# A change to a kernel

A Trainium2 kernel in raw Bass. Each change is traced through the code before it is run; then its result is given, and at the end why.

## The inputs

From the reference program:

~~~python
kernel_name = 'mk_flamingo_gated_d4_seqx_r8_aca9c9'
~~~

The reference program's inputs, by name, type and shape:

~~~text
x: float32 [16, 128, 128]
ctx_768: float32 [16, 77, 96]
g_xattn: float32 [4]
g_ffn: float32 [4]
L0_xattn_wq: float32 [128, 128]
L0_xattn_bq: float32 [128]
L0_xattn_wk: float32 [96, 128]
L0_xattn_bk: float32 [128]
L0_xattn_wv: float32 [96, 128]
L0_xattn_bv: float32 [128]
L0_xattn_wo: float32 [128, 128]
L0_xattn_bo: float32 [128]
L0_ffn_uzman_embeddings: float32 [8, 128]
L0_ffn_W1: float32 [8, 128, 512]
L0_ffn_b1: float32 [8, 512]
L0_ffn_W2: float32 [8, 512, 128]
L0_ffn_b2: float32 [8, 128]
L0_ffn_onbellek_durumu: float32 [8]
L1_xattn_Wq: float32 [128, 1024]
L1_xattn_Wk: float32 [96, 1024]
L1_xattn_Wv: float32 [96, 1024]
L1_xattn_Wo: float32 [1024, 128]
L1_xattn_bo: float32 [128]
L1_ffn_gate_w: float32 [128, 8]
L1_ffn_gate_b: float32 [8]
L1_ffn_expert_w: float32 [8, 128, 128]
L1_ffn_expert_b: float32 [8, 128]
L2_xattn_Wq: float32 [128, 128]
L2_xattn_bq: float32 [128]
L2_xattn_Wk: float32 [96, 128]
L2_xattn_bk: float32 [128]
L2_xattn_Wv: float32 [96, 128]
L2_xattn_bv: float32 [128]
L2_ffn_rms_w: float32 [128]
L2_ffn_gate_w: float32 [8, 128]
L2_ffn_W1: float32 [8, 128, 512]
L2_ffn_b1: float32 [8, 512]
L2_ffn_W2: float32 [8, 512, 128]
L2_ffn_b2: float32 [8, 128]
L3_xattn_Wq: float32 [128, 128]
L3_xattn_bq: float32 [128]
L3_xattn_Wk: float32 [96, 128]
L3_xattn_bk: float32 [128]
L3_xattn_Wv: float32 [96, 128]
L3_xattn_bv: float32 [128]
L3_xattn_Wo: float32 [128, 128]
L3_xattn_bo: float32 [128]
L3_ffn_W_fc: float32 [512, 128]
L3_ffn_ln_w: float32 [512]
L3_ffn_ln_b: float32 [512]
L3_ffn_W_proj: float32 [128, 512]
~~~

## The kernel

This version passes the check below. Parts that the changes do not touch are left out, as marked.

~~~python
from contextlib import ExitStack
import concourse.bass as bass
import numpy as np
from concourse import mybir
F32 = mybir.dt.float32
F32R = mybir.dt.float32r
U32 = mybir.dt.uint32
I32 = mybir.dt.int32
ALU = mybir.AluOpType
ACT = mybir.ActivationFunctionType
AX = mybir.AxisListType
P = 128
B = 16
# ... lines 14 to 18 left out
NG = B // GB
# ... lines 20 to 22 left out
HG = 4
# ... lines 24 to 37 left out
C_MASK = 128
C_PAD = C_MASK + HG
C_UP = C_PAD + P
# ... lines 41 to 50 left out
NCONST = C_IOTA + 32
def constants():
    c = np.zeros((P, NCONST), np.float32)
    c[:, C_ID:C_ID + P] = np.eye(P)
    for j in range(HG):
        c[:, C_MASK + j] = (np.arange(P) % 32) // D8 == j
        c[:, C_PAD + 32 * j + D8 * j:C_PAD + 32 * j + D8 * j + D8] = 1
# ... lines 58 to 70 left out
def build(nc, a, out):
    ctx = ExitStack()
    with ctx:
# ... lines 74 to 77 left out
        ps = ctx.enter_context(nc.psum_tensor("banks", [P, 8, 512], F32))
# ... lines 79 to 90 left out
        const = place("const", [P, NCONST])
        x = place("x", [P, B, D])
# ... lines 93 to 98 left out
        chi = place("chi", [P, B, SP], F32R)
        clo = place("clo", [P, B, SP], F32R)
# ... lines 101 to 107 left out
        idn = const[:, C_ID:C_ID + P]
# ... lines 109 to 145 left out
        pT = [place(f"pT{i}", [P, 4, 512], F32, lregion) for i in range(2)]
# ... lines 147 to 151 left out
        ctok = nc.alloc_sbuf_tensor_at("ctok", [SK, B, DC], F32, offset=wregion[0])
# ... lines 153 to 206 left out
        rr8 = place("rr8", [P, P], F32, s)
        oT8 = place("oT8", [P, P], F32, s)
        s = [sa, s[1]]
        oT = place("oT", [P, C1, P], F32, s)
# ... lines 211 to 219 left out
        ld = sems("loaded", "const", "x", "xrest", "ctx", "gate", "a", "r", "l1raw", "b", "l3")
        su = sems("setup", "zero", "rows", "hi", "lo", "tanh", "pe", "scratch", "plink", "vlink", "blank")
        fr = sems("front", "var", "rstd", "shift", "xn", "xt", "hi", "lo")
        h8 = sems("heads8", "w", "pads", "kst", "qst", "kmm", "khi", "klo", "kin", "kbd", "qmm", "qhi", "qlo", "qin", "vmm", "v",
                  "s", "max", "nt", "nq", "st", "exp", "o", "oT", "y", "x", "b")
# ... lines 225 to 228 left out
        h64 = sems("heads64", "qmm", "kmm", "vmm", "q", "k", "v", "s", "sub", "exp", "rden",
                   "prob", "t", "pT", "o", "oT", "y", "x")
# ... lines 231 to 241 left out
        def done(kind):
            return {"h8": (h8.x, B), "ff": (mo.x, 2), "h64": (h64.x, B), "mx": (mx.x, NG),
# ... lines 244 to 275 left out
        class Link:
            def __init__(self, eng, s_):
                self.eng, self.sem, self.n = eng, s_, 0
            def mark(self, ins):
                self.n += 1
                ins.then_inc(self.sem, 1)
            def wait(self, back=0):
                assert self.n > back
                self.eng.wait_ge(self.sem, self.n - back)
            def link(self, ins):
                self.mark(ins)
                self.wait()
        @block.sync
        def _(sp):
# ... lines 290 to 323 left out
            def experts(run):
# ... lines 325 to 340 left out
                if run == 0:
                    sp.wait_ge(h8.st, 4 * (B - GB))
# ... lines 343 to 385 left out
            sp.dma_start(const[:, :], a["const"]).then_inc(ld.const, 16)
# ... lines 387 to 393 left out
            sp.dma_start(x[:, GB:B, :], xd[:, GB:B, :]).then_inc(ld.xrest, 16)
# ... lines 395 to 456 left out
        def _(pool):
            def rsqrt_front(n):
# ... lines 459 to 463 left out
                pool.tensor_tensor(rstd[:, :], vv[:, :], const[:, C_HALF:C_HALF + GB], ALU.pow).then_inc(fr.rstd, 1)
# ... lines 465 to 471 left out
            def keys(run, b):
                g, T = b // GB, b + B * run
# ... lines 474 to 478 left out
                m = const[0:96, C_MASK:C_MASK + HG].unsqueeze(1).unsqueeze(3).to_broadcast([96, HG, HG, SP])
                pool.tensor_tensor(kbd[b % NB8][0:96, :, :, :].bitcast(F32R), kb, m, ALU.mult).then_inc(h8.kbd, 1)
            def token_roots(hh):
                pool.wait_ge(mo.var, hh + 1)
                pool.tensor_tensor(rstd8[:, :], vv8[:, :], const[:, C_HALF:C_HALF + HT], ALU.pow).then_inc(mo.rstd, 1)
            def length_roots(hh):
                pool.wait_ge(mo.nn, hh + 1)
                pool.tensor_tensor(rs[:, 1, :], rs[:, 0, :], const[:, C_PLUS:C_PLUS + HT], ALU.pow).then_inc(mo.rn, 1)
# ... lines 487 to 490 left out
            def heads8(run, phase):
                rows = a_raw[:, 4 * P:5 * P]
                for b in range(B):
                    if b + 2 < B:
# ... lines 495 to 503 left out
                    if run == 0 and b == 4:
                        pool.wait_ge(mo.w_ss, 1)
                        pool.tensor_tensor(emb_s[:, 1:2], emb_s[:, 0:1], const[0:E, C_PLUS:C_PLUS + 1], ALU.pow)\
# ... lines 507 to 538 left out
            pool.wait_ge(ld.const, 16)
# ... lines 540 to 620 left out
            for i in range(2):
                pool.memset(pT[i][:, :, :], 0.0)
            scratch8()
            collect(2)
            rsqrt_front(6 * NG)
            rsqrt_front(6 * NG + 1)
            keys(1, 0)
            keys(1, 1)
            collect(3)
            heads8(1, 6)
            for g in range(NG):
                if g < NG - 2:
                    rsqrt_front(g + 7 * NG + 2)
                pool.wait_ge(fr.xn, upto(g + 7 * NG))
                if g == 0:
                    pool.wait_ge(tn.w, 5)
                xt = x[:, GB * g:GB * g + GB, :]
                pool.tensor_tensor(xt, xt, cb[:, :].unsqueeze(1).to_broadcast([P, GB, D]), ALU.add).then_inc(tn.cb, 1)
                pool.wait_ge(tn.var, g + 1)
                pool.tensor_tensor(tv[:, 3, :], tv[:, 2, :], const[:, C_HALF:C_HALF + GB], ALU.pow).then_inc(tn.rstd, 1)
        @block.scalar
        def _(act):
            def copy(o_, i_, **kw):
                return act.activation(o_, i_, ACT.Copy, **kw)
            def scaled(gn, n):
                act.wait_ge(fr.shift, shifts(n))
                for t in range(GB):
                    ins = act.activation(xn[:, t, :], x[:, gn * GB + t, :], ACT.Identity, bias=mb[:, t:t + 1],
                                         scale=rstd[:, t:t + 1])
                ins.then_inc(fr.xn, 1)
            def front(n):
                if n in DROPPED:
                    return
                act.wait_ge(fr.xt, upto(n))
                if n in PLAIN:
                    copy(xT[n % 2], ps[:, 7, :]).then_inc(fr.lo, 1)
                else:
                    copy(xhi[:, :], ps[:, 7, :]).then_inc(fr.hi, 1)
            def attend(hs, G, scale, outputs, own_values):
                def exps(i, units):
                    for u in units:
                        act.wait_ge(hs.sub, 4 * (4 * G + i) + u + 1)
                        e_ = sh[i % 2][:, u, :, :].rearrange("p h t -> p (h t)")
                        act.activation(e_, e_, ACT.Exp, scale=scale).then_inc(hs.exp, 1)
                for i in range(GB + 2):
                    if i >= 2:
                        outputs(G, i - 2)
                    if i < GB:
                        exps(i, (0, 1))
                    if i == 0:
                        own_values(G, 0)
                        if G == 0:
                            front(2 * NG + 1)
                    if 1 <= i <= GB:
                        for u in range(4):
                            act.wait_ge(hs.t, 4 * (4 * G + i - 1) + u + 1)
                            copy(prob[0:SK, u, :], ps[0:SK, 2 + u, :]).then_inc(hs.pT, 1)
                    if i < GB:
                        exps(i, (2, 3))
                    if i == 0:
                        own_values(G, 1)
            def key_hi(run, g):
                act.wait_ge(h8.kmm, g + NG * run + 1)
                if g + NG * run >= 2:
                    act.wait_ge(h8.kst, 16 * (g + NG * run - 1))
                copy(kc[:, g % 2, 0, :], ps[:, 2 + g % 2, 0:GB * SP]).then_inc(h8.khi, 1)
            def pick_rows(run, first=0, last=NB8):
                act.wait_ge(h8.pads, 16 * (run + 1))
                for i in range(first, last):
                    ins = copy(kbd[i][96:P, :, :, :].rearrange("p u j t -> p (u j t)").bitcast(F32R),
                               k[1][96:P, :, :, :].rearrange("p u b t -> p (u b t)"))
                if last == NB8:
                    ins.then_inc(su.rows, 1)
            def heads8(run, phase):
                bq = a_raw[:, 5 * P:5 * P + 1]
                def query_hi(g):
                    G = g + NG * run
                    act.wait_ge(h8.qmm, G + 1)
                    if G:
                        act.wait_ge(h8.qin, 16 * 3 * G)
                    act.activation(qc[:, 0, :], ps[:, 7, :], ACT.Identity, bias=bq).then_inc(h8.qhi, 1)
                def own_values(g, bank):
                    G = g + NG * run
                    act.wait_ge(h8.vmm, G + 1)
# ... lines 705 to 711 stand in the diff
                        ins = copy(blocks, ps[0:SK, bank, b * P:b * P + P].rearrange("p (u j d) -> p u j d", u=4, j=HG))
                    ins.then_inc(h8.v, 1)
                def exps(b, units):
                    T = b + B * run
                    for u in units:
                        act.wait_ge(h8.st, 4 * T + u + 1)
# ... lines 718 to 724 stand in the diff
                    act.wait_ge(h8.nt, b + B * run + 1)
                    copy(q[b // GB % 2][96:P, :, b % GB, :].bitcast(F32R), ps[96:P, 6, 0:P].unsqueeze(1).to_broadcast([32, HG, P]))\
                        .then_inc(h8.nq, 1)
                if run == 0:
                    key_hi(0, 0)
                    pick_rows(0, 0, 1)
                query_hi(0)
                if run == 0:
                    for g in range(1, NG):
                        context(g)
                    pick_rows(0, 1)
                own_values(0, 0)
                for g in range(2 if run else 1, NG):
                    key_hi(run, g)
                    if run == 0 and g == 1:
                        scaled(1, 1)
                if run == 0:
                    act.wait_ge(ld.gate, 32)
                    act.activation(tg[:, :, :], tg[:, :, :], ACT.Tanh).then_inc(su.tanh, 1)
                front(NG * phase + 1)
                shift(0)
                for b in range(B):
                    g = b // GB
                    exps(b, (0, 1))
                    if b % GB == 3 and g < NG - 1 and NG * phase + g + 2 in ON_ACT:
                        scaled((g + 2) % NG, NG * phase + g + 2)
                    if b % GB == 0 and g < NG - 1:
                        query_hi(g + 1)
                    exps(b, (2, 3))
                    if b + 1 < B:
                        shift(b + 1)
                    if b % GB == 2 and g < NG - 1:
                        own_values(g + 1, 7)
                    if b % GB == 3 and g < NG - 1:
                        front(NG * phase + g + 2)
                    if run == 0 and b in (11, 12):
                        turned(0, b - 11)
                    if run == 0 and b == 15:
                        tanh(0)
            def turned(hh, a_):
                if hh and a_ == 0:
                    act.wait_ge(mo.r, hh)
                act.wait_ge(mo.turn, 2 * hh + a_ + 1)
                if hh >= 2:
                    copy(xT8[:, a_, :], ps[:, routed(hh)[a_], :], scale=rmsw[:, 0:1]).then_inc(mo.xT, 1)
                else:
                    copy(xT8[:, a_, :], ps[:, routed(hh)[a_], :]).then_inc(mo.xT, 1)
            def tanh(hh):
                act.wait_ge(mo.d, hh + 1)
                t_ = (rt[:, 3, :, :], rt[:, 2, :, :]) if hh >= 2 else (rs[:, 9, :], rs[:, 8, :])
                act.activation(t_[0], t_[1], ACT.Tanh, scale=0.5).then_inc(mo.tanh, 1)
            def experts(run, func):
                def hidden(T):
                    act.wait_ge(mo.h, T + 1)
                    act.wait_ge(wup_in[T % NW], 16 * (T // NW + 1))
                    if T >= 3:
                        act.wait_ge(mo.o, T - 2)
                    for c in range(NC_HID):
                        ins = act.activation(hT[T % 3][:, c, :], ps[:, T % 2, c * P:c * P + P], func,
                                             bias=wup[T % NW][:, HID + c:HID + c + 1])
                    ins.then_inc(mo.act, 1)
                if run:
                    tanh(2)
                turned(2 * run + 1, 0)
                turned(2 * run + 1, 1)
                tanh(2 * run + 1)
                for h in range(2):
                    hh = 2 * run + h
                    for i in range(TILES[run]):
                        hidden(BASE[hh] + i)
                        if hh == 1 and i in (5, 6, 12, 13):
                            j = (5, 6, 12, 13).index(i)
                            act.wait_ge(h64.qmm, j // 2 + 1)
                            copy(folded(0, j), ps[0:DC, 2 + j % 2, :].rearrange("p (c d) -> p c d", c=4)).then_inc(su.hi, 1)
                        if hh == 3 and 4 <= i < 6:
                            key_hi(1, i - 4)
                        if hh == 3 and i == 8:
                            pick_rows(1)
                        if hh == 3 and i == 14:
                            scaled(0, 6 * NG)
# ... lines 805 to 807 left out
            def heads64():
# ... lines 809 to 821 left out
                def outputs(g, b):
                    for half in range(2):
                        act.wait_ge(h64.o, 2 * (4 * g + b) + half + 1)
                        copy(oT[:, 4 * half:4 * half + 4, :].rearrange("p c t -> p (c t)"), ps[:, 6 + half, :])\
                            .then_inc(h64.oT, 1)
# ... lines 827 to 916 left out
        def _(pe):
# ... lines 918 to 931 left out
            def attend(hs, G, scores, own_values, values, project, prepare=None):
                for i in range(GB + 2):
# ... lines 934 to 945 left out
                    if 1 <= i <= GB:
                        for u in range(4):
                            if u == 2 and i >= 2:
                                project(G, i - 2)
                            if u % 2 == 0:
                                pe.wait_ge(hs.prob, 2 * (4 * G + i - 1) + u // 2 + 1)
                            if i >= 2:
                                pe.wait_ge(hs.pT, n - 8 + u + 1)
                            for h_ in range(4):
                                ins = pe.transpose(ps[0:SK, 2 + u, h_ * P:h_ * P + P], sh[(i - 1) % 2][:, u, h_, :], idn)
                            ins.then_inc(hs.t, 1)
                    if i < GB:
                        for u in (2, 3):
                            pe.wait_ge(hs.sub, n + u - 1)
                            scores(G, i, u).then_inc(hs.s, 1)
                    if i == 0:
                        own_values(G, 1)
                    if 1 <= i <= GB:
                        if i >= 2:
                            pe.wait_ge(hs.x, 4 * G + i - 1)
                        values(G, i - 1)
            def keys8(run, g):
                G = NG * run + g
                if g == 0:
                    pe.wait_ge(h8.w, run + 1)
                    if run:
                        pe.wait_ge(mo.xb, 8)
                if g >= 2:
                    pe.wait_ge(h8.klo, G - 1)
                if run == 0:
                    pe.wait_ge(su.lo, g + 1)
                split3(ps[:, 2 + g % 2, 0:GB * SP], tuple(w_[0:K1, 1, :] for w_ in w8),
                       tuple(c_[0:K1, GB * g:GB * g + GB, :].rearrange("p b t -> p (b t)") for c_ in (chi, clo)))\
                    .then_inc(h8.kmm, 1)
            def heads8(run, phase):
                G0, T0 = NG * run, B * run
                def queries(g):
                    pe.wait_ge(fr.lo, upto(g + NG * phase))
                    split3(ps[:, 7, :], tuple(w_[:, 0, :] for w_ in w8), xs).then_inc(h8.qmm, 1)
                def own_values(g, bank):
                    if g:
                        pe.wait_ge(h8.qlo, G0 + g + 1)
                    for b in range(GB):
                        ins = split3(ps[0:SK, bank, b * P:b * P + P],
                                     tuple(c_[0:K1, GB * g + b, 0:SK] for c_ in (chi, clo)),
                                     tuple(w_[0:K1, 2, :] for w_ in w8))
                    ins.then_inc(h8.vmm, 1)
                def next_front(g):
                    if g:
                        pe.wait_ge(h8.v, G0 + g)
                    else:
                        pe.wait_ge(h8.qlo, G0 + 1)
                    front(NG * phase + g + 1)
                def scores(b, pair):
                    T, q_ = T0 + b, q[b // GB % 2]
                    if pair == 0 and b % GB == 0:
                        pe.wait_ge(h8.qin, 16 * 3 * (G0 + b // GB + 1))
                    if pair == 0:
                        pe.wait_ge(h8.kbd, T + 1)
                    if T or pair:
                        pe.wait_ge(h8.max, 2 * T + pair)
                    for i in range(2):
                        ins = pe.matmul(ps[:, i, 0:HG * SP], q_[0:96, 2 * pair + i, b % GB, :].bitcast(F32R),
                                        kbd[b % NB8][0:96, 2 * pair + i, :, :].rearrange("p j t -> p (j t)").bitcast(F32R),
                                        start=True, stop=True)
                    ins.then_inc(h8.s, 1)
                def turn_max(b):
                    T = T0 + b
                    pe.wait_ge(h8.max, 2 * T + 2)
                    if T:
                        pe.wait_ge(h8.nq, T)
                    pe.transpose(ps[:, 6, 0:P], nm8[:, :], idn).then_inc(h8.nt, 1)
                def shifted(b, units):
                    T, q_ = T0 + b, q[b // GB % 2]
                    for u in units:
                        if u == 0:
                            pe.wait_ge(h8.nq, T + 1)
                        if 4 * T + u >= 2:
                            pe.wait_ge(h8.exp, 4 * T + u - 1)
                        for j in range(HG):
                            ins = pe.matmul(ps[0:SK, 2 + u % 2, j * P:j * P + P], kbd[b % NB8][:, u, j, 0:SK].bitcast(F32R),
                                            q_[:, u, b % GB, :].bitcast(F32R), start=True, stop=True)
                        ins.then_inc(h8.st, 1)
# ... lines 1029 to 1042 stand in the diff
                        for j in range(HG):
                            at = (b % GB) * 512 + u * P + 32 * j
                            ins = pe.matmul(ps[32 * j:32 * j + 32, 4 + b % 2, 0:P], vp[b // GB % 2][:, at:at + 32],
                                            pT[b % 2][:, u, j * P:j * P + P], start=(u == 0), stop=(u == 3))
                    ins.then_inc(h8.o, 1)
                def project(b):
                    pe.wait_ge(h8.oT, T0 + b + 1)
                    o_ = ps[:, 4 + b % 2, 2 * P:3 * P]
                    pe.matmul(o_, oT8[:, :], a_raw[:, 3 * P:4 * P], start=True, stop=True).then_inc(h8.y, 1)
                if run == 0:
                    keys8(0, 0)
                queries(0)
                if run == 0:
                    for g in range(1, NG):
                        context(g)
                own_values(0, 0)
                for g in range(2 if run else 1, NG):
                    keys8(run, g)
                next_front(0)
                pe.wait_ge(su.rows, run + 1)
                pe.wait_ge(su.scratch, 3 if run else 1)
                pe.wait_ge(h8.klo, G0 + NG)
                pe.wait_ge(h8.v, G0 + 1)
                scores(0, 0)
                scores(0, 1)
                turn_max(0)
                for b in range(B + 2):
                    g = b // GB
                    if b + 1 < B:
                        scores(b + 1, 0)
                    if b < B:
                        shifted(b, (0, 1))
                    if 1 <= b <= B:
                        sums(b - 1)
                    if b % GB == 0 and g < NG - 1:
                        queries(g + 1)
                    if b >= 2:
                        project(b - 2)
                    if b + 1 < B:
                        scores(b + 1, 1)
                    if b < B:
                        shifted(b, (2, 3))
                    if 1 <= b <= B:
                        values(b - 1)
                    if b + 1 < B:
                        turn_max(b + 1)
                    if b % GB == 2 and g < NG - 1:
                        if run and g == 2:
                            pe.wait_ge(tn.w, 1)
                        if run == 0 and g == 1:
                            pe.wait_ge(mo.w, 1)
                        own_values(g + 1, 7)
                    if b % GB == 3 and g < NG - 1:
                        next_front(g + 1)
                    if run == 0 and b == 5:
                        gate_rows(0)
                    if run == 0 and b in (11, 12):
                        turn(0, b - 11)
                    if run == 0 and b == 13:
                        logits(0)
                    if run == 0 and b == B:
                        ranks(0)
                    if run and b == 9:
                        ternary_scale()
                    if run and b == 13:
                        ternary_means()
                    if run and b == B:
                        pe.wait_ge(tn.w, 2)
                        pe.wait_ge(h8.max, 2 * (T0 + B))
                        hidden3(0)
                        pe.wait_ge(tn.w, 5)
                        front(NG * phase + NG + 1)
            def gate_rows(run):
                n_ = E if run else 2 * E
                if run:
                    pe.wait_ge(ld.r, 16 * 9)
                else:
                    pe.wait_ge(mo.w_ss, 2)
                    pe.wait_ge(h8.qlo, 3)
                for j in range(n_ // E):
                    ins = pe.transpose(ps[:, 6 if run else 7, 8 * j:8 * j + E], emb[2 * run][:, 2 * j, :],
                                       const[0:E, C_ID:C_ID + E])
# ... lines 1125 to 1144 left out
            def ranks(hh):
# ... lines 1146 to 1148 left out
                pe.matmul(o_, const[:, C_TRI:C_TRI + P], asg[:, 0, 4:5 + HT, :].rearrange("p t e -> p (t e)"),
                          start=True, stop=False)
                pe.matmul(o_, const[:, C_ONE:C_ONE + P], asg[:, 1, 3:4 + HT, :].rearrange("p t e -> p (t e)"),
# ... lines 1152 to 1243 left out
            def heads64():
# ... lines 1245 to 1286 left out
                def values(g, b):
                    for c in range(C1):
                        if c % 2 == 0:
                            pe.wait_ge(h64.pT, 4 * (4 * g + b) + c // 2 + 1)
# ... lines 1291 to 1297 left out
                def project(g, b):
                    pe.wait_ge(ld.l1raw, 96)
                    pe.wait_ge(h64.oT, 2 * (4 * g + b) + 2)
                    for c in range(C1):
                        ins = pe.matmul(ps[:, 6, 0:P], oT[:, c, :], wo1[:, c, :], start=(c == 0), stop=(c == C1 - 1))
# ... lines 1303 to 1310 left out
                def first_units(between):
                    pe.wait_ge(h64.sub, 4 * B)
# ... lines 1313 to 1349 left out
            def head128():
# ... lines 1351 to 1356 left out
                for g in range(NG + 1):
# ... lines 1358 to 1382 left out
                    if g:
                        pe.wait_ge(h1.nT, g)
                        for b in range(GB):
                            o_ = ps[0:SK, 5, b * P:b * P + P]
                            pe.matmul(o_, k2[i][:, b, 0:SK], q2[i][:, b * P:b * P + P], start=True, stop=False)
                            ins = pe.matmul(o_, const[0:GB, C_SELB + b * SK:C_SELB + b * SK + SK], nT2[:, :],
# ... lines 1389 to 1410 left out
            def ternary_scale():
                pe.wait_ge(tn.sum, 1)
                pe.wait_ge(h8.qlo, NG + 3)
                pe.matmul(ps[:, 7, 0:2], const[:, C_ONE:C_ONE + P], ta[:, 8:10], start=True, stop=True)\
                    .then_inc(tn.gamma, 1)
            def ternary_means():
                pe.wait_ge(tn.w, 3)
                pe.wait_ge(fr.lo, upto(7 * NG))
                for c in range(NC_HID):
                    pe.matmul(ps[:, 7, 0:P], const[:, C_ONE:C_ONE + P], wl[:, c, :],
# ... lines 1421 to 1425 left out
            def ternary():
                def outputs(g):
# ... lines 1428 to 1439 left out
                    for t in range(GB):
                        bank, at = 4 + t // 2, t % 2 * 256 + D + 1
                        ins = pe.matmul(ps[:, bank, at:at + 1], gs[:, 2, t * P:t * P + P], const[:, C_ONE:C_ONE + 1],
# ... lines 1443 to 1451 left out
            pe.wait_ge(ld.const, 16)
            pe.wait_ge(ld.ctx, 16)
            def context(g):
                for b in range(GB):
                    ins = pe.transpose(ps[0:DC, 3 + g, b * SP:b * SP + SK], ctok[:, GB * g + b, :],
                                       const[0:SK, C_ID:C_ID + SK])
# ... lines 1458 to 1470 left out
        def _(dve):
# ... lines 1472 to 1474 left out
            def along(col, n=E):
                return const[:, col:col + n].unsqueeze(1).to_broadcast([P, GB, n])
            def group(t_, g, w=1):
                return t_[:, bass.ds(g, w), :]
            def front_a(gn, n):
# ... lines 1480 to 1483 left out
                for t in range(GB):
                    lk.mark(dve.bn_stats(st[:, t, :], x[:, bass.ds(gn * GB + t, 1), :].rearrange("p o d -> p (o d)")))
                lk.wait()
                for t in range(GB):
                    lk.mark(dve.bn_aggr(mv[:, t, 0:2], st[:, t, :]))
                if n - 1 in ON_ACT:
                    dve.wait_ge(fr.shift, shifts(n - 1))
                lk.wait()
                if n in ON_ACT:
                    dve.tensor_reduce(nmean[:, :].unsqueeze(2), mv[:, :, 0:1], AX.X, ALU.add, negate=True)
                dve.tensor_reduce(vv[:, :].unsqueeze(2), mv[:, :, 1:3], AX.X, ALU.add).then_inc(fr.var, 1)
            def front_b(gn, n):
                if n in DROPPED or n in ON_ACT:
                    return
                dve.wait_ge(fr.rstd, upto(n))
                if n in PLAIN and n - 1 in PLAIN:
                    dve.wait_ge(fr.xt, upto(n - 1))
                for t in range(GB):
                    ins = dve.tensor_scalar(xn[:, t, :], x[:, bass.ds(gn * GB + t, 1), :].rearrange("p o d -> p (o d)"),
                                            mv[:, t, 0:1], rstd[:, t:t + 1], ALU.subtract, ALU.mult)
                ins.then_inc(fr.xn, 1)
            def front_c(n):
                if n in DROPPED or n in PLAIN:
                    return
                dve.wait_ge(fr.hi, split_upto(n))
                dve.tensor_tensor(xlo[:, :], ps[:, 7, :], f32(xhi[:, :]), ALU.subtract).then_inc(fr.lo, 1)
            def add_to_x(tile_, w, in_, scalar, s_):
                xt = x[:, bass.ds(tile_, w), :].rearrange("p o d -> p (o d)")
                dve.scalar_tensor_tensor(out=xt, in0=in_, scalar=scalar, in1=xt, op0=ALU.mult, op1=ALU.add).then_inc(s_, 1)
            def attend(hs, G, add, folded_keys, between, prepare=None):
                for i in range(GB + 2):
                    if i == GB:
                        between()
                    if i < GB:
                        n = 4 * (4 * G + i)
                        for pair in range(2):
                            for u in (2 * pair, 2 * pair + 1):
                                dve.wait_ge(hs.s, n + u + 1)
                                s_ = ps[:, u % 2, 0:4 * SP].rearrange("p (h t) -> p h t", h=4)[:, :, 0:SK]
                                lk.mark(dve.tensor_reduce(top_s[:, 4 * u:4 * u + 4].unsqueeze(2), s_, AX.X, ALU.max))
                            for u in (2 * pair, 2 * pair + 1):
                                s_ = ps[:, u % 2, 0:4 * SP].rearrange("p (h t) -> p h t", h=4)[:, :, 0:SK]
                                lk.wait(back=1 - u % 2)
                                dve.tensor_tensor(sh[i % 2][:, u, :, :], s_,
                                                  top_s[:, 4 * u:4 * u + 4].unsqueeze(2).to_broadcast([P, 4, SK]),
                                                  ALU.subtract).then_inc(hs.sub, 1)
                            if pair == 0 and i >= 2:
                                add(G, i - 2)
                            if i == 0 and G < NG - 1:
                                folded_keys(G + 1, pair)
                            dve.wait_ge(hs.exp, n + 2 * pair + 2)
                            e_ = sh[i % 2][:, 2 * pair:2 * pair + 2, :, :].rearrange("p u h t -> p (u h) t")
                            lk.link(dve.tensor_reduce(den[:, 8 * pair:8 * pair + 8].unsqueeze(2), e_, AX.X, ALU.add))
                            dve.reciprocal(rd[i % 2][:, 8 * pair:8 * pair + 8], den[:, 8 * pair:8 * pair + 8])\
                               .then_inc(hs.rden, 1)
                    else:
                        if i > GB and prepare:
                            prepare(lambda: add(G, i - 2))
                        else:
                            add(G, i - 2)
            def heads8_weights(run):
                dve.wait_ge(ld.a, 16 * (run + 1))
                w_ = a_raw[:, 0:3 * P].rearrange("p (j n) -> p j n", j=3)
                lk.link(dve.tensor_copy(w8[0][:, :, :], w_))
                dve.tensor_tensor(w8[1][:, :, :], w_, f32(w8[0][:, :, :]), ALU.subtract).then_inc(h8.w, 1)
            def key_lo(run, g):
                dve.wait_ge(h8.khi, g + NG * run + 1)
                dve.tensor_tensor(kc[:, g % 2, 1, :], ps[:, 2 + g % 2, 0:GB * SP], f32(kc[:, g % 2, 0, :]), ALU.subtract)\
                   .then_inc(h8.klo, 1)
            def heads8(run, phase, between=None):
                layer = 3 * run
                G0, T0 = NG * run, B * run
                bq = a_raw[:, 5 * P:5 * P + 1]
                def query_lo(g):
                    dve.wait_ge(h8.qhi, G0 + g + 1)
                    dve.scalar_tensor_tensor(out=qc[:, 1, :], in0=ps[:, 7, :], scalar=bq, in1=f32(qc[:, 0, :]),
                                             op0=ALU.add, op1=ALU.subtract).then_inc(h8.qlo, 1)
                def maxima(b, pair):
                    dve.wait_ge(h8.s, 2 * (T0 + b) + pair + 1)
                    s_ = ps[:, 0:2, 0:HG * SP].rearrange("p u (j t) -> p u j t", j=HG)[:, :, :, 0:SK]
                    m_ = nm8[:, 96 + 8 * pair:104 + 8 * pair].rearrange("p (u j) -> p u j", u=2).unsqueeze(3)
# ... lines 1565 to 1575 stand in the diff
                        dve.wait_ge(h8.b, 2 * G0 + b // GB + 1)
                    add_to_x(b, 1, ps[:, 4 + b % 2, 2 * P:3 * P], tg[:, 0, layer:layer + 1], h8.x)
                if run == 0:
                    key_lo(0, 0)
                query_lo(0)
                if run == 0:
                    dve.wait_ge(ld.xrest, 16)
                    front_a(1, NG * phase + 1)
                    for g in range(1, NG):
                        context_lo(g)
                    front_b(1, NG * phase + 1)
                for g in range(2 if run else 1, NG):
                    key_lo(run, g)
                if run == 0:
                    dve.wait_ge(su.tanh, 1)
                dve.wait_ge(su.scratch, 3 if run else 1)
                maxima(0, 0)
                maxima(0, 1)
                for b in range(B + 2):
                    g = b // GB
                    n = NG * phase + g + 1
                    if b % GB == 0 and g < NG:
                        front_c(n)
                    if b + 1 < B:
                        maxima(b + 1, 0)
                    if b % GB == 3 and g < NG - 1 + run:
# ... lines 1602 to 1607 stand in the diff
                        query_lo(g + 1)
                    if b == 2 and between:
                        between()
                        wait_done(dve, "ff", 2)
                    if run and b in (6, 10, 11, 12, 14):
                        ternary_weights((6, 10, 11, 12, 14).index(b))
                    if b % GB == 2 and g < NG - 1 + run:
                        front_a((g + 2) % NG, n + 1)
                    if run == 0 and b == 6:
                        gate_rows(0)
                    if 1 <= b <= B:
                        normalise(b - 1)
                    if run == 0:
                        first_route(b)
            def over8(ap, n=E):
                return ap.unsqueeze(2).to_broadcast([P, HT, n])
            def along8(col, n=E):
                return const[:, col:col + n].unsqueeze(1).to_broadcast([P, HT, n])
            R = [rt[:, i, :, :] for i in range(12)]
            S = [rs[:, i, :] for i in range(12)]
            def first_best(s_, best, hit, tie, one):
                lk.link(dve.tensor_reduce(best, s_, AX.X, ALU.max))
                lk.link(dve.tensor_tensor(hit, s_, over8(best), ALU.is_equal))
                lk.link(dve.tensor_tensor(hit, hit, along8(C_DOWN), ALU.mult))
                lk.link(dve.tensor_reduce(tie, hit, AX.X, ALU.max))
                lk.link(dve.tensor_tensor(one, hit, over8(tie), ALU.is_equal))
            def stats8(hh, a_):
                for t in range(GB * a_, GB * a_ + GB):
                    lk.mark(dve.bn_stats(st8[:, t, :], x[:, HT * (hh % 2) + t, :]))
            def variance8(hh):
                lk.wait()
                for t in range(HT):
                    lk.mark(dve.bn_aggr(mv8[:, t, 0:2], st8[:, t, :]))
                lk.wait()
                if hh >= 2:
                    dve.tensor_scalar(vv8[:, :], mv8[:, :, 1], 1.0 + 1e-6, 1e-11, ALU.mult, ALU.add).then_inc(mo.var, 1)
                else:
                    dve.tensor_reduce(vv8[:, :].unsqueeze(2), mv8[:, :, 1:3], AX.X, ALU.add).then_inc(mo.var, 1)
            def norm8(hh, a_):
                dve.wait_ge(mo.rstd, hh + 1)
                if hh >= 2:
                    dve.wait_ge(mo.scat, moves(hh - 1))
                for t in range(GB * a_, GB * a_ + GB):
                    ins = dve.tensor_scalar(xn8[hh % 2][:, t, :], x[:, HT * (hh % 2) + t, :], mv8[:, t, 0:1],
                                            rstd8[:, t:t + 1], ALU.subtract, ALU.mult)
                ins.then_inc(mo.xn, 1)
                if a_ == 0 and hh < 2:
                    lk.link(dve.tensor_tensor(S[2], mv8[:, :, 1], rstd8[:, :], ALU.mult))
                    dve.scalar_tensor_tensor(out=S[0], in0=S[2], scalar=float(D), in1=rstd8[:, :],
                                             op0=ALU.mult, op1=ALU.mult).then_inc(mo.nn, 1)
            def running_counts():
                lk.link(dve.tensor_tensor(asg[:, 1, 4:4 + HT, :], asg[:, 0, 4:4 + HT, :], asg[:, 0, 3:3 + HT, :], ALU.add))
                lk.link(dve.tensor_tensor(asg[:, 2, 4:4 + HT, :], asg[:, 1, 4:4 + HT, :], asg[:, 1, 2:2 + HT, :], ALU.add))
                dve.tensor_tensor(asg[:, 1, 4:4 + HT, :], asg[:, 2, 4:4 + HT, :], asg[:, 2, 0:HT, :], ALU.add).then_inc(mo.asg, 1)
            def route_top2(hh, part):
                if part == 0:
                    dve.wait_ge(mo.r, hh + 1)
                    o_ = ps[:, routed(hh)[0], 0:HT * 16].rearrange("p (t e) -> p t e", e=16)
                    lk.mark(dve.tensor_copy(R[2], o_[:, :, 0:E]))
                    lk.mark(dve.tensor_copy(R[1], o_[:, :, E:2 * E]))
                    dve.wait_ge(mo.rn, hh + 1)
                    lk.link(dve.tensor_scalar(S[4], S[1], 1e-8, None, ALU.add))
                    lk.link(dve.reciprocal(S[5], S[4]))
                    lk.link(dve.tensor_tensor(R[0], R[1], over8(S[5]), ALU.mult))
                    lk.mark(dve.tensor_tensor(R[1], R[0], rowb[0][:, :].unsqueeze(1).to_broadcast([P, HT, E]), ALU.add))
                elif part == 1:
                    lk.link(dve.tensor_reduce(S[6], R[2], AX.X, ALU.min))
                    lk.link(dve.tensor_tensor(R[3], R[2], over8(S[6]), ALU.is_equal))
                    lk.link(dve.tensor_tensor(R[4], R[3], along8(C_UP), ALU.mult))
                    lk.link(dve.tensor_reduce(S[7], R[4], AX.X, ALU.max))
                    lk.link(dve.tensor_tensor(R[5], R[4], over8(S[7]), ALU.is_equal))
                    lk.link(dve.scalar_tensor_tensor(out=R[6], in0=R[5], scalar=-1e30, in1=R[1], op0=ALU.mult,
                                                     op1=ALU.add))
                elif part == 2:
                    first_best(R[6], S[10], R[7], S[11], R[9])
                else:
                    lk.link(dve.scalar_tensor_tensor(out=R[10], in0=R[9], scalar=-3e30, in1=R[6], op0=ALU.mult,
                                                     op1=ALU.add))
                    first_best(R[10], S[6], R[3], S[7], R[11])
                    dve.tensor_tensor(S[8], S[6], S[10], ALU.subtract).then_inc(mo.d, 1)
                    lk.link(dve.tensor_tensor(asg[:, 0, 4:4 + HT, :], R[9], R[11], ALU.add))
                    running_counts()
            def weigh_top2(hh, gate):
                w_ = share[hh % 2]
                dve.wait_ge(mo.tanh, hh + 1)
                lk.mark(dve.tensor_scalar(S[2], S[9], 0.5, 0.5, ALU.mult, ALU.add))
                lk.link(dve.tensor_scalar(S[3], S[9], -0.5, 0.5, ALU.mult, ALU.add))
                lk.mark(dve.tensor_scalar(w_[0][:, :], S[3], gate, None, ALU.mult))
                lk.link(dve.tensor_scalar(w_[1][:, :], S[2], gate, None, ALU.mult))
                lk.mark(dve.tensor_tensor(R[7], R[9], over8(w_[0][:, :]), ALU.mult))
# ... lines 1698 to 1710 left out
            def weigh_top1(hh, gate):
                w_ = share[hh % 2]
                dve.wait_ge(mo.tanh, hh + 1)
                lk.mark(dve.tensor_scalar(R[6], R[3], 1.0, None, ALU.add))
                lk.link(dve.tensor_scalar(R[7], R[3], -1.0, 1.0, ALU.mult, ALU.add))
                lk.link(dve.reciprocal(R[8], R[7]))
                lk.link(dve.tensor_tensor(R[4], R[6], R[8], ALU.mult))
                lk.link(dve.tensor_reduce(S[2], R[4], AX.X, ALU.add))
                lk.link(dve.reciprocal(S[3], S[2]))
                lk.link(dve.tensor_scalar(w_[0][:, :], S[3], gate, None, ALU.mult))
                dve.tensor_tensor(cw8[:, :, :], R[9], over8(w_[0][:, :]), ALU.mult).then_inc(mo.c, 1)
            def slots(hh):
# ... lines 1723 to 1727 left out
                lk.link(dve.tensor_tensor(cmp_, total.unsqueeze(2).to_broadcast([P, E, E]),
                                          const[:, C_FULL:C_FULL + E].unsqueeze(1).to_broadcast([P, E, E]), ALU.is_gt))
                lk.link(dve.tensor_reduce(tiles_, cmp_, AX.X, ALU.add))
                lk.link(dve.tensor_tensor(prod, tiles_.unsqueeze(1).to_broadcast([P, E, E]),
                                          const[:, C_BELOW:C_BELOW + E * E].rearrange("p (a b) -> p a b", a=E), ALU.mult))
                lk.link(dve.tensor_reduce(off, prod, AX.X, ALU.add))
                lk.mark(dve.tensor_tensor(end, off, tiles_, ALU.add))
# ... lines 1735 to 1737 left out
                for k_, one, tmp, sl_ in ((0, R[9], R[0], S[4]), (1, R[11], R[1], S[5]))[:chosen(hh)]:
                    lk.mark(dve.tensor_tensor(tmp, one, start[:, :, :], ALU.mult))
                lk.wait()
                for k_, one, tmp, sl_ in ((0, R[9], R[0], S[4]), (1, R[11], R[1], S[5]))[:chosen(hh)]:
                    lk.mark(dve.tensor_reduce(sl_, tmp, AX.X, ALU.add))
                lk.wait()
# ... lines 1744 to 1749 left out
                lk.link(dve.tensor_tensor(ahead, const[0:1, C_IOTA:C_IOTA + nt].unsqueeze(2).to_broadcast([1, nt, E]),
# ... lines 1751 to 1764 left out
            def gate_lengths(part):
# ... lines 1766 to 1770 left out
                else:
                    dve.wait_ge(mo.w_rt, 1)
                    lk.link(dve.tensor_scalar(emb_s[:, 2:3], emb_s[:, 1:2], 1e-8, None, ALU.add))
                    lk.link(dve.reciprocal(emb_s[:, 3:4], emb_s[:, 2:3]))
# ... lines 1775 to 1801 left out
            def experts(run):
# ... lines 1803 to 1841 left out
                def combine(hh, k_, a_):
# ... lines 1843 to 1846 left out
                    for t in range(GB * a_, GB * a_ + GB):
                        xt = x[:, HT * (hh % 2) + t, :]
                        if k_:
                            lk.wait(back=7)
# ... lines 1851 to 1854 left out
                        else:
                            lk.mark(ins)
# ... lines 1857 to 1947 left out
            def mixed_weights(g):
# ... lines 1949 to 1951 left out
                lk.link(dve.reciprocal(MS[2], MS[1]))
                lk.mark(dve.tensor_tensor(gate_at(g, 3), gate_at(g, 2), over(MS[2]), ALU.mult))
# ... lines 1954 to 1958 left out
                lk.link(dve.reciprocal(MS[6], MS[5]))
# ... lines 1960 to 1964 left out
            def mixed():
                def weighted(g, t0):
                    for e in range(4):
                        for t in (t0, t0 + 1):
                            if e == 0:
                                dve.wait_ge(mx.o, 8 * g + 2 * t + 2)
                            else:
                                lk.wait(back=0 if e == 3 and t > t0 else 1)
# ... lines 1973 to 1976 left out
                            if e < 3:
                                lk.mark(ins)
# ... lines 1979 to 1999 left out
            def head128():
                def outputs(g):
                    for i in range(2):
                        dve.wait_ge(h1.o, 2 * g + i + 1)
                        lk.mark(dve.reciprocal(rden[:, 2 * i:2 * i + 2].unsqueeze(2),
                                               ps[:, (6, 4)[i], 0:2 * (D + 1)].rearrange("p (b d) -> p b d", b=2)[:, :, D:D + 1]))
                    lk.wait()
# ... lines 2007 to 2041 left out
            def ternary_weights(part):
# ... lines 2043 to 2049 left out
                if part == 1:
# ... lines 2051 to 2053 left out
                    lk.mark(dve.tensor_scalar(ta[:, 12:14], ta[:, 10:12], 0.5, None, ALU.mult))
# ... lines 2055 to 2073 left out
            def ternary():
                front_c(7 * NG + 1)
                for g in range(NG):
# ... lines 2077 to 2088 left out
                    lk.mark(dve.tensor_scalar(tv[:, 0, :], sum_, 1.0 / HID, None, ALU.mult))
# ... lines 2090 to 2104 left out
            lk.mark(dve.memset(mv[:, :, 2:3], 1e-5))
            lk.mark(dve.memset(mv8[:, :, 2:3], 1e-5))
            for i in range(2):
                ins = dve.memset(pT[i][:, :, :], 0.0)
            ins.then_inc(su.blank, 1)
            dve.wait_ge(ld.const, 16)
# ... lines 2111 to 2129 left out
def kernel(**inputs):
# ... lines 2131 to 2170 left out
    given["const"] = constants()
# ... lines 2172 to 2174 left out
    o = nc.dram_tensor("out_0", (B, P, D), F32, kind="ExternalOutput").ap()
# ... lines 2176 to 2183 left out
~~~

## The check

Each version is built for the chip and then run in the instruction-level simulator with its race detector on. The run must end, and the outputs must be finite and agree with the reference within bounds. A version can fail by a data race, a semaphore race, a deadlock, NaN or inf, wrong values, a read of memory that it has not written, or a refusal by the build. The simulator fills memory that was never written with NaN and refuses most reads of bytes that still belong to an earlier tile.

## Change 1, to the kernel above

~~~diff
--- before.py
+++ after.py
@@ -705,7 +705,7 @@
                     if g == 0:
                         act.wait_ge(su.scratch, 3 if run else 1)
                     if g >= 2:
-                        act.wait_ge(h8.o, 4 * (G - 1))
+                        act.wait_ge(h8.o, 8 * (G - 1))
                     for b in range(GB):
                         blocks = vp[g % 2][0:SK, b * 512:b * 512 + 4 * (P + D8)].rearrange("p (u w) -> p u w", u=4)
                         blocks = blocks[:, :, 0:P].rearrange("p u (j w) -> p u j w", j=HG)[:, :, :, 0:D8]
@@ -718,7 +718,7 @@
                         if T == 0 and u == 0:
                             act.wait_ge(su.blank, 1)
                         if u == 0 and T >= 2:
-                            act.wait_ge(h8.o, T - 1)
+                            act.wait_ge(h8.o, 2 * (T - 1))
                         act.activation(pT[b % 2][0:SK, u, :], ps[0:SK, 2 + u % 2, :], ACT.Exp, scale=D8 ** -0.5)\
                            .then_inc(h8.exp, 1)
                 def shift(b):
@@ -1029,14 +1029,15 @@
                 def sums(b):
                     T = T0 + b
                     pe.wait_ge(h8.exp, 4 * T + 4)
-                    if T >= 2:
-                        pe.wait_ge(h8.x, T - 1)
                     for u in range(4):
                         for j in range(HG):
-                            pe.matmul(ps[32 * j:32 * j + 32, 4 + b % 2, P:2 * P],
-                                      const[:, C_PAD + 32 * u:C_PAD + 32 * u + 32],
-                                      pT[b % 2][:, u, j * P:j * P + P], start=(u == 0), stop=(u == 3))
+                            ins = pe.matmul(ps[32 * j:32 * j + 32, 6, P:2 * P],
+                                            const[:, C_PAD + 32 * u:C_PAD + 32 * u + 32],
+                                            pT[b % 2][:, u, j * P:j * P + P], start=(u == 0), stop=(u == 3))
+                    ins.then_inc(h8.o, 1)
                 def values(b):
+                    if T0 + b >= 2:
+                        pe.wait_ge(h8.x, T0 + b - 1)
                     if b % GB == 0:
                         pe.wait_ge(h8.v, G0 + b // GB + 1)
                     for u in range(4):
@@ -1565,11 +1566,14 @@
                     dve.tensor_reduce(m_, s_, AX.X, ALU.max, negate=True).then_inc(h8.max, 1)
                 def normalise(b):
                     T = T0 + b
-                    dve.wait_ge(h8.o, T + 1)
-                    lk.link(dve.reciprocal(rr8[:, :], ps[:, 4 + b % 2, P:2 * P]))
+                    lk.wait()
+                    dve.wait_ge(h8.o, 2 * T + 2)
                     if T:
                         dve.wait_ge(h8.y, T)
                     dve.tensor_tensor(oT8[:, :], ps[:, 4 + b % 2, 0:P], rr8[:, :], ALU.mult).then_inc(h8.oT, 1)
+                def reciprocals(b):
+                    dve.wait_ge(h8.o, 2 * (T0 + b) + 1)
+                    lk.mark(dve.reciprocal(rr8[:, :], ps[:, 6, P:2 * P]))
                 def add(b):
                     dve.wait_ge(h8.y, T0 + b + 1)
                     if b % GB == 0:
@@ -1602,6 +1606,8 @@
                         front_b((g + 2) % NG, n + 1)
                     if b >= 2:
                         add(b - 2)
+                    if 1 <= b <= B:
+                        reciprocals(b - 1)
                     if b + 1 < B:
                         maxima(b + 1, 1)
                     if b % GB == 0 and g < NG - 1:
~~~

### Trace

1. Hunks in the diff's order.
   - ACT `own_values`: the `h8.o` threshold goes from `4 * (G - 1)` to `8 * (G - 1)`.
   - ACT `exps`: the `h8.o` threshold goes from `T - 1` to `2 * (T - 1)`.
   - PE `sums`: the output moves from bank `4 + b % 2` to bank 6, columns P:2P. The `h8.x` wait leaves, and an `h8.o` increment is added.
   - PE `values`: it gains the `h8.x` wait.
   - DVE `normalise`: the reciprocal leaves it; it now has `lk.wait()` and waits for `h8.o` at 2T+2. The new `reciprocals(b)` waits for 2T+1, reads bank 6 and writes `rr8`.
   - DVE loop: `reciprocals(b - 1)` is placed after `add(b - 2)` and before `maxima(b + 1, 1)`.

2. Do the `h8.o` counts agree? PE issues sums(b) in trip b+1 and values(b) later in the same trip. After sums(T) the count is 2T+1, after values(T) it is 2T+2. For T=0 these are 1 and 2; for T=31 they are 63 and 64. `exps` at T needs values(T-2), which brings the count to 2(T-1). `own_values` at G needs the 4(G-1) earlier tiles, 8(G-1) increments. Both increments come from PE, and the PSUM page says matmuls start and complete in program order, so each count has one meaning. Printed waits agree; a wait on `h8.o` in left-out lines cannot be checked.

3. Is the reciprocal's result waited for? `reciprocals` marks through `lk`, and `normalise` does `lk.wait()` on the latest mark before it reads `rr8`. Any marks in between only raise the target. The next overwrite of `rr8`, by reciprocals(b), comes after add(b-1) on DVE, whose `h8.y` wait is met by project(b-1), and that waited for normalise(b-1)'s `h8.oT`. Operands are legal: a PSUM fp32 read into SBUF by VectorE. This part holds.

4. Could the new waits form a cycle? Trip b=5. DVE runs maxima(6,0), add(3), reciprocals(4), maxima(6,1). add(3) needs project(3), which PE runs in trip 5 after sums(4). project(3) needs normalise(3), from DVE's trip 4. sums(4) needs exps(4,3), and PE's shifted(5,(0,1)) before it needs exps from ACT, which need values(3) from PE's trip 4. PE's scores(6,1) needs maxima(6,0), already issued on DVE. No cycle appears. values(4) needs x at 4, that is add(3), which follows project(3), so it can proceed too.

5. Bank 4 or 5 after the move of the `h8.x` wait. values(b) writes columns 0:P and waits for x at T-1, i.e. add(b-2), the last reader of that bank parity. sums no longer touches these banks, so its wait could go as far as they are concerned. Whether it is missed in bank 6 is taken up below.

6. Bank 6 also holds turn_max's transpose (columns 0:P) and ACT's read in `shift`. The PSUM page makes a PE write collide with another engine's access in the same bank and quadrant even at other columns.
   - sums(b-1) against shift(b): shifted(b, u=0) comes first on PE and does `pe.wait_ge(h8.nq, T + 1)`, so shift(b) has finished. shift(b+1) waits for turn_max(b+1), which PE issues after sums(b-1). Ordered. In trip 16 the last shift, shift(15), was already covered by shifted(15).
   - turn_max(b+1) against reciprocals(b-1): turn_max waits `h8.max` at 2(T0+b+1)+2, i.e. maxima(b+1,1), which DVE issues after reciprocals(b-1). VectorE is strict FIFO and the next operation starts only when the pipe empties. Ordered.
   - ACT's shift(b+1) follows turn_max(b+1), hence also follows reciprocals(b-1). Its overlap with reciprocals(b) is excluded since sums(b) comes after shift(b+1).

7. Accumulation bits in bank 6: sums has u outer and j inner; each j is its own quadrant, start at u=0 and stop at u=3. No transpose comes between, as turn_max is outside the loop. Groups in different quadrants are independent. Closed.

8. What holds sums(b-1) until reciprocals(b-2) has read the same columns of bank 6? There is now just one buffer instead of two.
   - Trip b=5: scores(6,0) on PE waits `h8.max` at 2·6=12, which maxima(5,1) gives. DVE issued that in trip 4 after reciprocals(3). So sums(4) follows reciprocals(3).
   - Trip b=15: no scores, since 16 < 16 is false. But in trip 14 turn_max(15) waited for max at 32, maxima(15,1), which DVE issued after reciprocals(13). sums(14) follows reciprocals(13).
   - Trip b=16: sums(15) must follow reciprocals(14), which DVE issues in trip 15. There `if b + 1 < B` is false, so no maxima follows it.

9. Every PE wait between sums(14) and sums(15), in run 0:
   - project(13): `h8.oT` at 14, normalise(13), DVE trip 14.
   - scores and queries in trip 15: none.
   - shifted(15,(2,3)): `h8.exp` at 61 and 62, from ACT.
   - values(14): `h8.x` at 13, add(12), DVE trip 14.
   - turn_max, own_values and next_front in trip 15: none, as b+1=16 and g=3.
   - trip 16: no scores or shifted; sums(15) waits only `h8.exp` at 64.

10. Can the ACT chain bring DVE's order in? exps(15,·) waits `h8.st` (PE) and, at u=0, `h8.o` at 28, values(13). In ACT's trip 15 there is no shift, query_hi or scaled before exps(15,3); `tanh(0)` stands after it. So nothing there depends on DVE's trip 15.

11. DVE side of trip 15: add(13) waits for project(13), then reciprocals(14) waits `h8.o` at 29, sums(14). It can be delayed by add(13) or front work while PE goes through shifted(15,(2,3)), values(14) and sums(15). No semaphore relates its read of `ps[:, 6, P:2P]` to the write by sums(15). The removed `pe.wait_ge(h8.x, T - 1)` at T=15 would have reached only add(13), also before reciprocals(14) on DVE. The same occurs in run 1 with T=31, where the counts shift by T0 alone.

12. Remaining places: `turn`, `logits` and `ranks` use banks given by lines left out, so a further clash in bank 6 cannot be judged. The first tile, sums(0), has no earlier reciprocal in its run.

13. Weighing: counts, link and deadlock checks close. The one found fault is the write-after-read on bank 6 between sums(15) and reciprocals(14), unordered on every schedule, also a PE-write/VectorE-read bank conflict. Usual timing may let the reciprocal finish first, so values could be right, but a race detector goes by order. The forecast is a data race at the end of the first heads8 run.

Verdict before the run: it fails with a data race (chance of passing: 8 in 100).

### Result

The version failed with a data race.

~~~text
PsumBankConflict: PSUM bank conflict (core 0): PE WRITE(banks) and the earlier DVE READ(banks) both use PSUM bank 6, partitions 0-31, and nothing orders them: the earlier instruction is DVE instruction #188 and engine PE is only synchronized with DVE instructions through #175.
Prior Instruction I-11984 : DVE Reciprocal wait:S[heads8_o]>=29 out=[dt.float32@rr8_175_set:[[128, 128], [1, 128]]] in=[dt.float32@banks_set+3200:[[4096, 128], [1, 128]]]  update:S[setup_vlink]++1
Current Instruction I-4754 :  PE Matmult wait:S[heads8_exp]>=64 out=[dt.float32@banks_set+3200:[[4096, 32], [1, 128]]] in=[dt.float32@pT1_112_set:[[2048, 128], [1, 128]], dt.float32@const_49_set+132:[[964, 128], [1, 32]]] start_tensor_calc=True stop_tensor_calc=False tile_size=(128, 32) tile_position=(0, 0) 
~~~

## Trying a fix

Steps 8, 9 and 11 found it: the Matmult is sums(15), with `heads8_exp` at 64; the Reciprocal, DVE #188 with `heads8_o` at 29, is reciprocals(14). PE knows DVE only through #175. The last tile's `sums` needs `h8.oT` at T, which normalise(14) gives after that read.

~~~diff
--- before.py
+++ after.py
@@ -1030,4 +1030,6 @@
                     T = T0 + b
                     pe.wait_ge(h8.exp, 4 * T + 4)
+                    if b == B - 1:
+                        pe.wait_ge(h8.oT, T)
                     for u in range(4):
                         for j in range(HG):
~~~

normalise(14) waits for the reciprocal's mark before it raises `h8.oT` to 15, or 31 in run 1, so sums(15) follows the read. It needs values(14), already issued by PE, and project(14) waits for the same count directly after sums(15), so no cycle is added. Earlier tiles keep the order through `h8.max`. The remaining risk is `ranks(0)` or later work in bank 6 on left-out lines, next to reciprocals(15). Chance of passing: 84 in 100.

The patched version passed the check.

The pass confirms the order given to sums(15), and shows no clash in bank 6 over the left-out lines that the forecast left open; the patched version was not run on a chip. The patch cures the fault. For the last tile, `sums` now waits for `normalise(14)`, multiplication included, a little more than the read itself, where before only `project(14)` did, and that overlap is given up. The rest of the change stays.

## Why change 1 failed

The deciding rule, in the message and on the Trainium skill's PSUM page, is that two engines on one bank and quadrant need an order. Before the change the banks alternated, so `h8.x` at T-1 covered the reciprocal two tiles back, the last one in that bank. That page reports PSUM_COLLISION and wrong reads on overlap, so results on a chip could be wrong; no chip run is shown.

The trace in hindsight. The trace's forecast was right, with the right cause. Steps 8 to 11 decided it.

Step 4 has two false counts. "values(4) needs x at 4, that is add(3)": `T0 + b - 1` gives 3, which is `add(2)`. "exps from ACT, which need values(3) from PE's trip 4": `shifted(5,(0,1))` waits `h8.exp` at 19 and 20, tile 4, whose `h8.o` threshold is 2·3 = 6, `values(2)` from trip 3. Both true waits are earlier, so the absence of a cycle stands.

Step 6's "the next operation starts only when the pipe empties" is too wide: the VectorE page lets an operation that is not held start earlier, so the order there rests on the FIFO queue and `h8.max`. In step 11 the "front work" stands before `reciprocals(14)` in trip 15 only in run 1, by `g < NG - 1 + run`; in run 0 `add(13)` alone stands before it in that trip.

Step 12 left `turn`, `logits` and `ranks` open over unprinted lines; the patched version's pass settles that for the checker. Run 1's race is likely; the message names only run 0, and no run tested the wait of run 1 alone.

To carry over. When a double-buffered PSUM result is put into one bank, find the wait that orders each rewrite after the previous read, and follow it into the last trips, where guards such as `if b + 1 < B` remove the instructions that carried that order.
